# A change to a kernel

A Trainium2 kernel in raw Bass. Each change is traced through the code before it is run; then its result is given, and at the end why.

## The inputs

The reference program's inputs, by name, type and shape:

~~~text
x: float32 [3125, 128]
src: int32 [53125]
dst: int32 [53125]
edge_attr_32: float32 [53125, 32]
L0_gnn_W: float32 [128, 128]
L0_gnn_att: float32 [256]
L0_gnn_bias: float32 [128]
L1_gnn_Wq: float32 [128, 128]
L1_gnn_bq: float32 [128]
L1_gnn_Wk: float32 [128, 128]
L1_gnn_bk: float32 [128]
L1_gnn_Wv: float32 [128, 128]
L1_gnn_bv: float32 [128]
L1_gnn_We: float32 [32, 8]
L1_gnn_be: float32 [8]
L1_gnn_Wo: float32 [128, 128]
L1_gnn_bo: float32 [128]
L1_gnn_gamma: float32 [128]
L1_gnn_beta: float32 [128]
~~~

## The kernel

This version passes the check below. Parts that the changes do not touch are left out, as marked.

~~~python
from contextlib import ExitStack
import concourse.bass as bass
from concourse import mybir
F32 = mybir.dt.float32
BF16 = mybir.dt.bfloat16
I32 = mybir.dt.int32
ALU = mybir.AluOpType
ACT = mybir.ActivationFunctionType
AX = mybir.AxisListType
NODES, EDGES, F, ED, H = 3125, 53125, 128, 32, 8
DH = F // H
P = 128
BN = 125
BLOCKS = NODES // BN
TILES = -(-EDGES // P)
FULL = EDGES // P
REST = EDGES - FULL * P
GV = P // H
GROUPS = -(-(TILES + BLOCKS - 1) // GV)
VISITS = GROUPS * GV
USED = TILES + BLOCKS - 1
LASTQ = -(-(USED - (GROUPS - 1) * GV) // (P // 32))
QUARTERS = 4 * (GROUPS - 1) + LASTQ
SUMMED = QUARTERS * 4
UNROLL = 3
QV = 4
# ... lines 27 to 31 left out
W1 = 2 * F
ROW = 2 * P + 2
ATTR_C = 16
AG = -(-TILES // ATTR_C)
# ... lines 36 to 39 left out
CHUNKS = [(s, min(3, BLOCKS - s)) for s in range(0, BLOCKS, 3)]
PAIRS = -(-BLOCKS // 2)
FOURS = -(-BLOCKS // 4)
NORM_CHUNKS = 3
KV_BEHIND = 3
# ... lines 45 to 50 left out
def gnn_kernel(nc, x, src, dst, edge_attr, w0, att, bias0, wq, bq, wk, bk, wv, bv, we, be, wo, bo, gamma,
# ... lines 52 to 55 left out
    def sem(name):
        return ctx.enter_context(nc.semaphore(name))
    def wait(eng, s, value):
        if not isinstance(value, int) or value > 0:
            if isinstance(s, Signal):
                eng.wait_ge(s.s, s.base + value)
            else:
                eng.wait_ge(s, value)
    with ctx:
        edge_rows = nc.dram_tensor("edge_rows", (TILES + 1, ROW), I32, kind="Internal").ap()
        bias_rows = nc.dram_tensor("bias_rows", (TILES + 1, P * H), F32, kind="Internal").ap()
        attr_tail = nc.dram_tensor("attr_tail", (AG * ATTR_C, ED), F32, kind="Internal").ap()
        lid_rows = nc.dram_tensor("lid_rows", (VISITS, P), BF16, kind="Internal").ap()
        table0 = nc.dram_tensor("table0", (NODES, W0), F32, kind="Internal").ap()
        table1 = nc.dram_tensor("table1", (NODES, W1), F32, kind="Internal").ap()
        xs = sb("xs", [BN, BLOCKS, F])
        hn = sb("hn", [BN, BLOCKS, F])
        h0b = sb("h0b", [P, VISITS * H])
        h0 = h0b[0:BN, 0:BLOCKS * W0].rearrange("p (b f) -> p b f", f=W0)
        ebias = h0b[:, 0:VISITS * H].rearrange("p (v h) -> p v h", h=H)
        nd = sb("nd", [BN, BLOCKS, 2 * H])
        nd3 = sb("nd3", [BN, BLOCKS, 3, 2 * H], BF16)
        acc = sb("acc", [BN, BLOCKS, H * SLOT])
        qe = sb("qe", [P, VISITS * H])
        eb_nat = qe[:, 0:VISITS * H]
        q_sb = qe[0:BN, 0:BLOCKS * F].rearrange("p (b f) -> p b f", f=F)
        G = sb("G", [P, UNROLL, GV, W1])
        kv = G[0:BN, :, :, :].rearrange("p u v f -> p (u v f)")[:, 0:BLOCKS * W1].rearrange(
            "p (b f) -> p b f", f=W1)
        work = G[0:BN, :, :, :].rearrange("p u v f -> p (u v f)")[:, 0:BLOCKS * F].rearrange(
            "p (b f) -> p b f", f=F)
        work2 = G[0:BN, :, :, :].rearrange("p u v f -> p (u v f)")[:, BLOCKS * F:2 * BLOCKS * F].rearrange(
# ... lines 88 to 92 left out
        S = sb("S", [P, UNROLL, GV, BN])
# ... lines 94 to 97 left out
        prod = sb("prod", [P, UNROLL, QV * F])
        attr_in = prod
# ... lines 100 to 117 left out
        HT_all = S_flat[:, 0:BLOCKS * BN]
        dst_nat, before_, below, cuts, lid_v, cmpb, iota_i, lid_b_ = views(S_flat, 0, (
            (TILES // QV, (QV * P,), I32), (TILES // QV, (2 * (BLOCKS - 1), QV), F32), (TILES // QV, (2, BLOCKS - 1), F32),
            (VP, (7, BLOCKS - 1), F32), (VP, (VK, P), F32), (VP, (3 * VK, BLOCKS - 1), F32), (P, (P,), I32),
# ... lines 122 to 125 left out
        nst_, rows_f = views(PV[:, :, :, :].rearrange("p v h k -> p (v h k)"), 0, (
            (BN, (6, BLOCKS * H), F32), (VP, (VK, ROW), F32)))
        nst = nst_.rearrange("p k (b h) -> p k b h", h=H)
        pen = sb("pen", [P, GROUPS, P + 1], BF16)
# ... lines 130 to 132 left out
        first_lid = sb("first_lid", [H, GROUPS])
# ... lines 134 to 156 left out
        thr_row = sb("thr_row", [P, BLOCKS - 1])
        thr_i = sb("thr_i", [P, BLOCKS - 1], I32)
# ... lines 159 to 161 left out
        ones_b = sb("ones_b", [P, BN], BF16)
        lid_ring = sb("lid_ring", [32 * (UNROLL - 1) + 1, GV * P], BF16)
        headmask = sb("headmask", [P, H])
        Vsel = sb("Vsel", [P, GV])
        HselT = sb("HselT", [H, GV, H])
        Hsel = sb("Hsel", [P, H])
        E0 = sb("E0", [P, H])
        pad_i = sb("pad_i", [1, 2, P + 2], I32)
        FL = sb("FL", [TILES // QV, 2, QV])
        vstat = sb("vstat", [VP, 10, VK])
        tidx = sb("tidx", [VP, VK], I32)
        chain_b = sb("chain_b", [VP, 2, VK, H])
        w0n = sb("w0n", [F, F])
        attc = sb("attc", [P, 2])
        attblk = sb("attblk", [P, 2 * H])
        WA = sb("WA", [P, F + 2 * H])
        Wqkv = sb("Wqkv", [P, 3 * F])
        Wo = sb("Wo", [P, F])
        WeBD = sb("WeBD", [P, QV, H])
        rowv = sb("rowv", [BN, 7, F])
        be_r = sb("be_r", [P, H])
        st = sb("st", [BN, 6, BLOCKS])
# ... lines 184 to 189 stand in the diff
        ms = bank[4:6]
        sT = bank[6]
        sm = bank[7]
        s_dst, s_w0, s_w, s_er, s_bz, s_acc0, s_eps = (sem(n) for n in (
            "dst_in", "first_weights_in", "weights_in", "edge_rows_out", "bias_pad_out", "sums_cleared", "eps_set"))
        s_x = [sem(f"x_in{k}") for k in range(len(X_PARTS))]
        s_tail = sem("attr_tail_out")
        s_r = sem("rows_of_weights_in")
        s_attr = [sem(f"attr_in{k}") for k in range(UNROLL)]
        s_rows = sem("rows_in")
        s_const = sem("constants")
        s_pool = sem("pool_done")
        s_v = sem("vector_done")
        s_fl, s_cuts = sem("tiles_below"), sem("tiles_below_summed")
        s_tidx, s_rowsf, s_vlid = sem("tile_index"), sem("rows_as_float"), sem("visit_ids")
        s_lidb, s_lidout = sem("row_ids"), sem("row_ids_out")
        s_lid = [sem(f"row_ids_in{u}") for u in range(UNROLL)]
        s_vt, s_vte = sem("visit_transposes"), sem("visit_copies")
        s_pent, s_pene = sem("pen_spread"), sem("pen_copied")
        s_penfree = sem("pen_bank_free")
        s_idx0 = sem("first_indices")
        s_watt, s_wps, s_wc = sem("att_blocks"), sem("weights_products"), sem("weights_ready")
        s_tab = [sem("table0_out"), sem("table1_out")]
# ... lines 213 to 218 stand in the diff
        LOOP_SEMS = dict(S_ready=QUARTERS, distances=QUARTERS, t_done=QUARTERS, st_ready=QUARTERS, expanded=QUARTERS, qk_done=0,
                         score_parts=GROUPS, scores_ready=GROUPS, es_ready=GROUPS, scoreT=GROUPS, esT_ready=GROUPS,
                         smax_ready=GROUPS, edge_scans=2 * GROUPS, rh_ready=GROUPS, hop1=GROUPS, x_done=GROUPS,
                         carry=GROUPS, u_done=GROUPS, hop2=GROUPS, cc_mul=GROUPS, cc_done=GROUPS, f_done=GROUPS,
                         m_done=GROUPS, dd_ready=2 * GROUPS, p_ready=GROUPS, ps_ready=GROUPS, pT=GROUPS, pcols=GROUPS,
                         pv_ready=QUARTERS, mm_done=SUMMED, acc_added=SUMMED, df=2 * GROUPS, r8_ready=GROUPS,
                         ohf_ready=GROUPS, al_mm=GROUPS, al_ready=GROUPS, rescaled=GROUPS,
                         pcur_ready=GROUPS, rows_added=BLOCKS)
        loop_sem = {k: sem(k) for k in LOOP_SEMS}
        class Layer:
            def __init__(self, n):
                self.sem = {k: sem(f"{k}_{n}") for k in NODE_SEMS} | loop_sem
                self.base = {k: (n == 1) * v for k, v in LOOP_SEMS.items()}
            def __getitem__(self, k):
                return Signal(self.sem[k], self.base.get(k, 0))
        L = [Layer(0), Layer(1)]
        s_gath = [[sem(f"gathered_{u}_{j}") for j in range(GV // QV)] for u in range(UNROLL)]
        a_T, a_Te, a_mm, a_out = sem("attrT_ps"), sem("attrT"), sem("bias_mm"), sem("bias_sb")
        s_fin_on, s_fT, s_fTe, s_fo, s_fh = (sem(n) for n in ("mean_msgs", "msgsT_ps", "msgsT", "projected", "projected_used"))
        NODE_SEMS = NODE_SEMS[:6]
        F_ = Layer("f")
        block = ctx.enter_context(nc.Block())
        def quarters(g):
            return 0 if g < 0 or g >= GROUPS else LASTQ if g == GROUPS - 1 else 4
        def gathered(n, u, j, i):
            rounds = sum(j < quarters(g) for g in range(u, GROUPS, UNROLL))
            return 16 * QV * (i + 1 + n * rounds)
        def node_bank(k):
            return (ex + ms)[k % 4]
        def run_groups(step, behind=2):
            for g in range(GROUPS + behind):
                step(g, g % UNROLL, g // UNROLL, quarters(g), 0 < g <= GROUPS, quarters(g - 2))
        def has_attr(g, new):
            return new > 0 and not (isinstance(g, int) and g >= AG)
        def attr_done(q):
            return min(q + 1, AG) if isinstance(q, int) else q + 1
        @block.sync
        def _(sp):
            x_v = x.rearrange("(b p) f -> p b f", p=BN)
            def load_x(k):
                b0, b1 = CHUNKS[X_PARTS[k][0]][0], sum(CHUNKS[X_PARTS[k][1] - 1])
# ... lines 260 to 275 left out
            for k, w in enumerate((wq, wk, wv)):
                sp.dma_start(Wqkv[:, F * k:F * k + F], w).then_inc(s_w, 16)
# ... lines 278 to 282 left out
            sp.dma_start(attr_tail[m:AG * ATTR_C, :], ones[0:AG * ATTR_C - m, 0:ED]).then_inc(s_tail, 16)
# ... lines 284 to 296 left out
            sp.wait_ge(s_penfree, -(-GROUPS // 3))
            def step(g, u, i, new, mid, old):
# ... lines 299 to 303 left out
                to = attr_in[:, u, :]
                for lo, hi in ((0, 112), (112, 127)):
                    sp.dma_start(to[lo:hi, :],
                                 bass.AP(tensor=edge_attr.tensor, offset=lo * TILES * ED + g * (ATTR_C * ED),
                                         ap=[[TILES * ED, hi - lo], [1, ATTR_C * ED]])).then_inc(s_attr[u], 16)
                sp.dma_start(to[127:128, :], bass.AP(tensor=attr_tail.tensor, offset=g * (ATTR_C * ED),
                                                     ap=[[ATTR_C * ED, 1], [1, ATTR_C * ED]])).then_inc(s_attr[u], 16)
            run_groups(step, behind=0)
            sp.wait_ge(a_out, AG)
# ... lines 313 to 315 left out
            for p in range(PAIRS):
                b = slice(2 * p, min(2 * p + 2, BLOCKS))
                wait(sp, s_kvb, p + 1)
                for lo, hi in NODE_PARTS:
                    sp.dma_start(table1_v[lo:hi, b, :], kv[lo:hi, b, :]).then_inc(s_tab[1], 16)
# ... lines 321 to 332 left out
        def _(pool):
            n = [0]
            Rep4 = Rep.rearrange("p r (v h) -> p r v h", h=H)
            def then(ins):
                n[0] += 1
                ins.then_inc(s_pool, 1)
                pool.wait_ge(s_pool, n[0])
            then(pool.memset(dst_nat[96:TILES // QV, :], NODES - 1))
            pool.memset(pad_i[0:1, 0, 0:P], 0).then_inc(s_pool, 1)
            pool.memset(pad_i[0:1, 0, P:P + 2], -1).then_inc(s_pool, 1)
            pool.memset(pad_i[0:1, 1, :], PAD_DST).then_inc(s_pool, 1)
            n[0] += 3
            then(pool.memset(ones[:, :], 1.0))
            pool.sem_inc(s_const, 1)
            pool.memset(ident[:, :], 0.0).then_inc(s_pool, 1)
            pool.memset(HselT[:, :, :], 0.0).then_inc(s_pool, 1)
            pool.memset(Rep, 0.0).then_inc(s_pool, 1)
            n[0] += 3
            then(pool.memset(E0[:, :], 0.0))
            pool.iota(iota_i[:, :], pattern=[[1, P]], base=0, channel_multiplier=0).then_inc(s_pool, 1)
            pool.iota(thr_i[:, :], pattern=[[BN, BLOCKS - 1]], base=BN, channel_multiplier=0).then_inc(s_pool, 1)
            pool.iota(vcol_i[:, :], pattern=[[VP, VK]], base=0, channel_multiplier=1).then_inc(s_pool, 1)
# ... lines 355 to 359 left out
            pool.sem_inc(s_const, 1)
# ... lines 361 to 369 left out
            pool.sem_inc(s_const, 1)
# ... lines 371 to 375 left out
            for k, b in enumerate((bias0, bq, bk, bv, bo, gamma, beta)):
                pool.dma_start(rowv[:, k, :], b.rearrange("(a f) -> a f", a=1).to_broadcast([BN, F])).then_inc(s_r, 16)
            pool.dma_start(be_r[:, :], be.rearrange("(a f) -> a f", a=1).to_broadcast([P, H])).then_inc(s_r, 16)
            pool.wait_ge(s_v, 1)
# ... lines 380 to 405 left out
                        wait(pool, s["t_done"], 4 * q + 3)
                        wait(pool, s["mm_done"], GV * r + 8)
                    if v == 12:
                        wait(pool, s["expanded"], 4 * q + 3)
                        wait(pool, s["t_done"], 4 * q + 4)
                        wait(pool, s["mm_done"], GV * r + 12)
            def gathers(n, table, w):
                s = L[n]
                for g in range(GROUPS):
                    u = g % UNROLL
                    for j in range(quarters(g)):
                        if n == 1 and g == UNROLL - 1 and j == 0:
                            pool.wait_ge(s_ebt, VK * H)
                        wait(pool, s["pv_ready"], 4 * (g - UNROLL) + j + 1)
                        for v in range(QV * j, QV * j + QV):
                            pace(n, g, v)
                            pool.indirect_dma_start(
                                G[:, u, v, 0:w], None, table,
                                bass.IndirectOffsetOnAxis(ap=idx_all[:, g * GV + v:g * GV + v + 1], axis=0)
                            ).then_inc(s_gath[u][j], 16)
            pool.wait_ge(s_idx0, 1)
            pool.wait_ge(s_tab[0], 32 * len(CHUNKS))
# ... lines 428 to 433 stand in the diff
                                        bass.IndirectOffsetOnAxis(ap=tidx[:, k:k + 1], axis=0)).then_inc(s_ebin, 16)
            wait(pool, L[1]["halves"], len(CHUNKS))
            pool.memset(acc[:, :, :], 0.0).then_inc(s_acc0, 1)
            pool.wait_ge(s_tab[1], 32 * PAIRS)
            gathers(1, table1, W1)
        @block.scalar
        def _(act):
            act.dma_start(w0n[:, :], w0).then_inc(s_w0, 16)
            for k in range(2):
                act.dma_start(attc[:, k:k + 1], att.rearrange("(t p a) -> t p a", p=P, a=1)[k]).then_inc(s_w0, 16)
            act.dma_start(edge_rows[0:FULL, 0:P], src[0:FULL * P].rearrange("(t c) -> t c", c=P)).then_inc(s_er, 16)
            act.dma_start(edge_rows[1:FULL, P:ROW],
                          bass.AP(tensor=dst.tensor, offset=P - 1, ap=[[P, FULL - 1], [1, P + 2]])).then_inc(s_er, 16)
            act.wait_ge(s_const, 1)
            act.dma_start(edge_rows[0:1, P + 1:ROW], dst[0:P + 1].rearrange("(a c) -> a c", a=1)).then_inc(s_er, 16)
            act.dma_start(edge_rows[FULL:FULL + 1, 0:REST], src[FULL * P:EDGES].rearrange("(a c) -> a c", a=1)).then_inc(s_er, 16)
            act.dma_start(edge_rows[FULL:FULL + 1, P:P + 1 + REST],
                         dst[FULL * P - 1:EDGES].rearrange("(a c) -> a c", a=1)).then_inc(s_er, 16)
            act.dma_start(edge_rows[0:1, P:P + 1], pad_i[0:1, 0, P:P + 1]).then_inc(s_er, 16)
            act.dma_start(edge_rows[FULL:FULL + 1, REST:P], pad_i[0:1, 0, 0:P - REST]).then_inc(s_er, 16)
            act.dma_start(edge_rows[FULL + 1:FULL + 2, 0:P], pad_i[0:1, 0, 0:P]).then_inc(s_er, 16)
            act.dma_start(edge_rows[FULL:FULL + 1, P + 1 + REST:ROW], pad_i[0:1, 1, 0:P + 1 - REST]).then_inc(s_er, 16)
# ... lines 456 to 459 left out
            act.activation(WA[:, 0:F], sm[:, 0:F], ACT.Copy).then_inc(s_wc, 1)
            act.activation(WA[:, F:F + 2 * H], sm[:, F:F + 2 * H], ACT.Copy).then_inc(s_wc, 1)
# ... lines 462 to 465 left out
            def normalised(s, c, to, source, func):
                wait(act, s["scales"], c + 1)
                b0, nb = CHUNKS[c]
                for b in range(b0, b0 + nb):
                    last = act.activation(to[:, b, :], source[:, b, :], func, bias=st[:, 1, b:b + 1], scale=st[:, 5, b:b + 1])
                last.then_inc(s.sem["hn"], 1)
            def features0(n):
                b0, nb = CHUNKS[n]
                wait(act, L[0]["feat"], n + 1)
                got = ex[n % 2][0:BN, 0:nb * (F + 2 * H)].rearrange("p (b f) -> p b f", b=nb)
                act.activation(h0[:, b0:b0 + nb, :], got[:, :, 0:W0], ACT.Copy).then_inc(L[0].sem["feat_out"], 1)
                act.activation(nd[:, b0:b0 + nb, 0:H], got[:, :, W0:W0 + H], ACT.Copy).then_inc(L[0].sem["feat_done"], 1)
# ... lines 478 to 485 left out
            act.activation(idx_all[:, 0:VISITS], tp[0][:, 0:VISITS], ACT.Copy).then_inc(s_vte, 1)
            act.activation(lid[:, :], tp[1][:, 0:VISITS], ACT.Copy).then_inc(s_vte, 1)
            act.wait_ge(s_vte, 2)
            act.sem_inc(s_idx0, 1)
            act.wait_ge(s_vt, 3)
            for k, w in enumerate((H * SLOT, F, 3 * 2 * H)):
                act.activation(offs[k], ex[0][0:1, 0:VISITS], ACT.Copy, scale=float(w)).then_inc(s_vte, 1)
            act.wait_ge(s_vt, 4)
            for k in range(2):
                to = chain_pen[:, k, :].rearrange("p (g v) -> p g v", v=GV)
                act.activation(to[:, :, ::-1] if k else to, bank[4 + k][0:H, 0:VISITS].rearrange("p (g v) -> p g v", v=GV),
                               ACT.Copy, scale=BIG).then_inc(s_vte, 1)
            act.wait_ge(s_vt, 5)
            act.activation(first_lid[:, :], sm[0:H, 256:256 + GROUPS], ACT.Copy).then_inc(s_vte, 1)
            for c in range(-(-GROUPS // 3)):
                ng = min(3, GROUPS - 3 * c)
                act.wait_ge(s_pent, c + 1)
                wait(act, s_penfree, c - 1)
                act.activation(prod[:, c % 2, 0:ng * (P + 2)], ms[c % 2][:, 0:ng * (P + 2)], ACT.Copy,
                               scale=BIG).then_inc(s_pene, 1)
            def layer(n):
# ... lines 507 to 517 left out
                def evac(g, j):
                    wait(act, s["t_done"], 4 * g + j + 1)
                    wait(act, s["expanded"], 4 * (g - 1) + j + 1)
                    act.activation(ST[:, QV * j:QV * j + QV, :], tp[j % 2][0:BN, :].rearrange("p (v e) -> p v e", v=QV),
                                   ACT.Copy).then_inc(s.sem["st_ready"], 1)
                def step(g, u, i, new, mid, old):
# ... lines 524 to 526 left out
                    if mid and n == 0:
                        wait(act, s["scoreT"], q + 1)
                        wait(act, s["dd_ready"], 2 * q)
                        act.activation(esT[:, :], sT[:, P:2 * P], ACT.Copy).then_inc(s.sem["esT_ready"], 1)
# ... lines 531 to 547 left out
                    if n == 0 and mid and q < AG:
                        wait(act, a_mm, q + 1)
                        act.activation(eb_nat[:, bass.ds(q * (ATTR_C * H), ATTR_C * H)], sm[:, 256:256 + ATTR_C * H],
                                       ACT.Copy).then_inc(a_out, 1)
                    if new:
                        if n == 0 and has_attr(g, new):
                            wait(act, a_T, g + 1)
                            wait(act, a_mm, g)
                            act.activation(attrT[:, :], tp[0][:, :], ACT.Copy).then_inc(a_Te, 1)
                    if mid:
                        wait(act, s["al_mm"], q + 1)
                        wait(act, s["rescaled"], q)
                        act.activation(AL[:, :], sm[0:BN, 128:128 + H], ACT.Exp).then_inc(s.sem["al_ready"], 1)
                    if new:
                        wait(act, s["m_done"], g - UNROLL + 1)
                        if n == 0:
                            wait(act, s["ps_ready"], g - UNROLL + 1)
                        act.activation(pcur[:, u, :], pen_f[:, bass.ds(g * (P + 1), P + 1)], ACT.Copy).then_inc(s.sem["pcur_ready"], 1)
                    if n and quarters(g + 1):
                        one_hot(g + 1, following, 1)
                    if mid:
                        wait(act, s["pT"], q + 1)
                        wait(act, s["mm_done"], GV * q)
                        act.activation(PV[:, :, :, DH:DH + k].rearrange("p v h k -> p (v h) k"),
                                       sT[:, 2 * P:(2 + k) * P].rearrange("p (k c) -> p c k", k=k), ACT.Copy).then_inc(s.sem["pcols"], 1)
                run_groups(step)
# ... lines 574 to 587 stand in the diff
            act.wait_ge(s_qmm, FOURS)
            layer(1)
            def msgs_transposed(n):
                act.wait_ge(s_fT, n + 1)
                wait(act, s_fo, n - 1)
                nb = CHUNKS[n][1]
                act.activation(HT[:, n % 2, 0:nb * BN], tp[n % 2][:, 0:nb * BN], ACT.Copy).then_inc(s_fTe, 1)
            for k in range(len(CHUNKS) + 3):
                if k < len(CHUNKS):
                    msgs_transposed(k)
                if 0 <= k - 2 < len(CHUNKS):
                    spread(F_, k - 2)
                if 0 <= k - 3:
                    normalised(F_, k - 3, work, hn, ACT.Identity)
        @block.tensor
        def _(pe):
            regs = [pe.alloc_register(f"pe_off{k}") for k in range(GV)]
            t4 = TILES // QV
            pe.wait_ge(s_fl, 1)
            pe.matmul(bank[2][0:VP, 0:2 * (BLOCKS - 1)], ones[0:t4, 0:VP], below[:, :, :].rearrange("p w b -> p (w b)"),
                      start=True, stop=True).then_inc(s_cuts, 1)
            pe.wait_ge(s_watt, 1)
# ... lines 610 to 618 left out
            def features(n):
# ... lines 620 to 625 left out
                last.then_inc(L[0].sem["feat"], 1)
# ... lines 627 to 651 left out
            pe.matmul(sm[0:H, 256:256 + GROUPS], E0[:, :], lid[:, 0:VISITS:GV], start=True, stop=True).then_inc(s_vt, 1)
            pe.wait_ge(s_const, 3)
            pe.wait_ge(s_vte, 7)
            for c in range(-(-GROUPS // 3)):
                wait(pe, s_pene, c - 1)
                for g in range(3 * c, min(3 * c + 3, GROUPS)):
# ... lines 658 to 661 left out
            def layer(n):
# ... lines 663 to 665 left out
                def spread_ids(g, u, i, j):
# ... lines 667 to 671 left out
                    pe.matmul(tp[j % 2][0:BN, :], ones_b[32 * u:32 * u + 1, :], lid_ring[32 * u:32 * u + 1, j * QV * P:(j + 1) * QV * P],
# ... lines 673 to 679 left out
                def expand(g, j):
# ... lines 681 to 685 left out
                    for k in range(QV):
                        v = QV * j + k
                        off = pe.snap(regs[v], min_val=0, max_val=(BLOCKS - 1) * width)
# ... lines 689 to 705 left out
                def step(g, u, i, new, mid, old):
# ... lines 707 to 757 left out
                    if n == 0 and mid and q < AG:
# ... lines 759 to 763 left out
                        last.then_inc(a_mm, 1)
# ... lines 765 to 785 left out
                            last = pe.transpose(tp[0][:, k * P:k * P + P], attr_in[:, u, k * P:k * P + P], ident[:, :])
                        last.then_inc(a_T, 1)
                    if mid:
                        wait(pe, s["p_ready"], q + 1)
                        if n == 0:
                            wait(pe, s["ps_ready"], q + 1)
                            pe.transpose(sT[:, 3 * P:4 * P], PS[:, :], ident[:, :])
                        pe.transpose(sT[:, 2 * P:3 * P], EP[:, 0, :], ident[:, :]).then_inc(s.sem["pT"], 1)
                        wait(pe, s["r8_ready"], q + 1)
                        wait(pe, s["ohf_ready"], q + 1)
                        if n == 0:
                            wait(pe, a_out, attr_done(q))
                        pe.matmul(sm[0:BN, 128:128 + H], OHF[:, :], R8[:, :], start=True, stop=True).then_inc(s.sem["al_mm"], 1)
                    if 2 * old > 7:
                        sums(g, u, 7)
                run_groups(step)
            pe.wait_ge(s_w, 16 * 4)
            pe.wait_ge(s_r, 16 * 12)
            wait(pe, L[0]["feat_done"], len(CHUNKS) + 1)
            layer(0)
            def keys_values(n):
                b0, nb = CHUNKS[n]
                wait(pe, L[1]["hT"], n + 1)
# ... lines 809 to 816 stand in the diff
                    keys_values(n - 1)
            keys_values(len(CHUNKS) - 1)
            for i in range(FOURS):
                wait(pe, s_kvb, max(p + 1 for p in range(PAIRS) if p % 4 == i % 4))
                wait(pe, s_q, i - 3)
                for b in range(4 * i, min(4 * i + 4, BLOCKS)):
                    last = pe.matmul(node_bank(i)[0:BN, (b % 4) * F:(b % 4 + 1) * F], HT_all[:, b * BN:b * BN + BN],
                                     Wqkv[:, 0:F], start=True, stop=True)
                last.then_inc(s_qmm, 1)
            wait(pe, L[1]["hT"], len(CHUNKS))
            pe.wait_ge(s_ebin, 16 * VK)
            for h in range(H):
                wait(pe, s_ebe, h - 1)
                for k in range(VK):
                    pe.transpose(tp[h % 2][:, VP * k:VP * k + VP], bias_v[:, k, :, h], ident[0:VP, 0:VP]).then_inc(s_ebt, 1)
            pe.wait_ge(s_ebe, H)
            pe.wait_ge(s_q, FOURS)
            layer(1)
            def projected(n):
                b0, nb = CHUNKS[n]
                pe.wait_ge(s_fTe, n + 1)
                wait(pe, s_fh, n - 1)
# ... lines 839 to 852 left out
        def _(ve):
            n_v = [0]
            def then(ins):
                n_v[0] += 1
                ins.then_inc(s_v, 1)
                ve.wait_ge(s_v, n_v[0])
            regs = [ve.alloc_register(f"ve_off{k}") for k in range(GV)]
            ve.memset(WeBD[:, :, :], 0.0).then_inc(s_v, 1)
            ve.memset(D[:, :, :, :], LOW).then_inc(s_v, 1)
            n_v[0] += 2
            ve.memset(eps[:, :], 1e-5).then_inc(s_eps, 1)
            nb_ = BLOCKS - 1
            t4 = TILES // QV
            ve.wait_ge(s_const, 2)
            ve.tensor_copy(thr_row[:, :], thr_i[:, :]).then_inc(s_v, 1)
            n_v[0] += 1
            ve.memset(ones_b[:, :], 1.0).then_inc(s_v, 1)
            n_v[0] += 1
# ... lines 871 to 873 left out
            then(ve.tensor_tensor(before_.rearrange("p (w b) k -> p w b k", w=2),
                                  FL[:, :, :].unsqueeze(2).to_broadcast([t4, 2, nb_, QV]),
                                  thr_row[0:t4, :].unsqueeze(1).unsqueeze(3).to_broadcast([t4, 2, nb_, QV]), ALU.is_lt))
            ve.tensor_reduce(below.rearrange("p w b -> p (w b)"), before_, AX.X, ALU.add).then_inc(s_fl, 1)
            ve.tensor_scalar(vstat[:, 0, :], vcol[:, :], FAR, None, op0=ALU.subtract).then_inc(s_v, 1)
            ve.memset(cuts[:, 6, :], 0.0).then_inc(s_v, 1)
            ve.tensor_copy(iota_n[:, :], iota_i[:, :]).then_inc(s_v, 1)
            n_v[0] += 3
            ve.wait_ge(s_v, n_v[0])
# ... lines 883 to 885 left out
            then(ve.tensor_tensor(inside, first_in, last_in, ALU.subtract))
# ... lines 887 to 889 left out
            def visits_by_cut(to, limit, cut, op):
                then(ve.tensor_tensor(cmpb[:, VK * to:VK * to + VK, :], cut.unsqueeze(1).to_broadcast([VP, VK, nb_]),
                                      limit.unsqueeze(2).to_broadcast([VP, VK, nb_]), op))
            visits_by_cut(0, vstat[:, 0, :], visit, ALU.is_le)
            then(ve.tensor_reduce(vstat[:, 1, :], cmpb[:, 0:VK, :], AX.X, ALU.add))
            then(ve.tensor_tensor(vstat[:, 2, :], vcol[:, :], vstat[:, 1, :], ALU.subtract))
# ... lines 896 to 898 left out
            for k in range(2):
                ve.tensor_scalar(attblk[:, k * H:k * H + H], headmask[:, :], attc[:, k:k + 1], None, op0=ALU.mult).then_inc(s_v, 1)
            n_v[0] += 2
            ve.wait_ge(s_v, n_v[0])
            ve.sem_inc(s_watt, 1)
# ... lines 904 to 923 left out
            def transposed0(n):
                wait(ve, L[0]["hT_ps"], n + 1)
                wait(ve, L[0]["feat"], n - 1)
                nb = CHUNKS[n][1]
                ve.tensor_copy(HT[:, n % 2, 0:nb * BN], tp[n % 2][:, 0:nb * BN]).then_inc(L[0].sem["hT"], 1)
            def visit_blocks():
                then(ve.tensor_scalar(vstat[:, 3, :], vstat[:, 2, :], float(TILES), None, op0=ALU.min))
                then(ve.tensor_scalar(vstat[:, 4, :], vstat[:, 3, :], FAR, None, op0=ALU.subtract))
                visits_by_cut(1, vstat[:, 3, :], first_in, ALU.is_le)
                visits_by_cut(2, vstat[:, 4, :], tile, ALU.is_lt)
                ve.tensor_reduce(vstat[:, 5, :], cmpb[:, VK:2 * VK, :], AX.X, ALU.add).then_inc(s_v, 1)
                n_v[0] += 1
                then(ve.tensor_reduce(vstat[:, 6, :], cmpb[:, 2 * VK:3 * VK, :], AX.X, ALU.add))
                then(ve.tensor_tensor(vstat[:, 1, :], vstat[:, 1, :], vstat[:, 5, :], ALU.add))
                then(ve.tensor_tensor(vstat[:, 1, :], vstat[:, 1, :], vstat[:, 6, :], ALU.subtract))
                then(ve.tensor_scalar(vstat[:, 5, :], vstat[:, 1, :], float(BLOCKS - 1), None, op0=ALU.min))
                then(ve.tensor_scalar(vstat[:, 6, :], vstat[:, 5, :], float(BN), None, op0=ALU.mult))
            def visit_rows():
# ... lines 942 to 944 left out
                ve.tensor_tensor(vstat[:, 7, :], rows_f[:, :, P], rows_f[:, :, 2 * P], ALU.subtract).then_inc(s_v, 1)
                ve.tensor_tensor(vstat[:, 8, :], rows_f[:, :, P + 1], rows_f[:, :, 2 * P + 1], ALU.subtract).then_inc(s_v, 1)
                n_v[0] += 2
                then(ve.tensor_tensor(lid_v[:, :, :], rows_f[:, :, P + 1:2 * P + 1],
                                      vstat[:, 6, :].unsqueeze(2).to_broadcast([VP, VK, P]), ALU.subtract))
                then(ve.tensor_copy(chain_b[:, :, :, :].rearrange("p m k h -> p (m k) h"),
                                    vstat[:, 7:9, :].rearrange("p m k -> p (m k)").unsqueeze(2).to_broadcast([VP, 2 * VK, H])))
                ve.sem_inc(s_vlid, 1)
# ... lines 953 to 971 left out
            wait(ve, L[0]["feat_done"], len(CHUNKS))
            then(ve.tensor_tensor(nst[:, 0, :, :], h0[:, :, F:W0], nd[:, :, 0:H], ALU.add))
            ve.scalar_tensor_tensor(nd[:, :, H:2 * H], nst[:, 0, :, :], SLOPE, nst[:, 0, :, :], op0=ALU.mult,
                                    op1=ALU.max).then_inc(s_v, 1)
            n_v[0] += 1
            ve.wait_ge(s_v, n_v[0])
            then(ve.tensor_copy(nd3[:, :, 0, :], nd[:, :, :]))
            then(ve.tensor_tensor(nd[:, :, :], nd[:, :, :], nd3[:, :, 0, :], ALU.subtract))
            then(ve.tensor_copy(nd3[:, :, 1, :], nd[:, :, :]))
            then(ve.tensor_tensor(nd[:, :, :], nd[:, :, :], nd3[:, :, 1, :], ALU.subtract))
            ve.tensor_copy(nd3[:, :, 2, :], nd[:, :, :]).then_inc(L[0].sem["feat_done"], 1)
            ve.wait_ge(s_w, 16 * 4)
            ve.wait_ge(s_r, 16 * 12)
            ve.tensor_reduce(Hsel[:, :], ident[:, :].rearrange("p (v h) -> p h v", h=H), AX.X, ALU.add).then_inc(s_v, 1)
            ve.tensor_scalar(Wqkv[:, 0:F], Wqkv[:, 0:F], DH ** -0.5, None, op0=ALU.mult).then_inc(s_v, 1)
            n_v[0] += 2
            then(ve.tensor_scalar(rowv[:, 1, :], rowv[:, 1, :], DH ** -0.5, None, op0=ALU.mult))
            for c in range(-(-GROUPS // 3)):
                ng = min(3, GROUPS - 3 * c)
                ve.wait_ge(s_pene, c + 1)
                d = prod[:, c % 2, 0:ng * (P + 2)].rearrange("p (g e) -> p g e", g=ng)
                ve.tensor_tensor(pen[:, 3 * c:3 * c + ng, :], d[:, :, 0:P + 1], d[:, :, 1:P + 2], ALU.subtract).then_inc(s_penfree, 1)
            ve.wait_ge(s_penfree, -(-GROUPS // 3))
            ve.wait_ge(s_vte, 8)
            ve.wait_ge(s_bz, 16)
            def layer(n):
                s = L[n]
                k = 2 - n
                acc_f = acc[:, :, :].rearrange("p b f -> p (b f)")
                def step(g, u, i, new, mid, old):
                    q, r = g - 1, g - 2
                    uq, ur = (u + 2) % UNROLL, (u + 1) % UNROLL
                    score = sT[:, 0:P] if n else smax[:, :]
                    p0 = pcur[:, uq, 0:P]
                    p1 = pcur[:, uq, 1:P + 1]
                    d, e = D[:, uq, :, :], D[:, u, :, :]
                    off = []
                    def load_offsets(k):
                        if old:
                            half = regs[k * GV // 2:(k + 1) * GV // 2]
                            ve.load(half, offs[0][:, bass.ds(r * GV + k * (GV // 2), GV // 2)])
                            off.extend(ve.snap(x, min_val=0, max_val=(BLOCKS - 1) * H * SLOT) for x in half)
                    def node_rows(j):
                        if j >= new or n == 1:
                            return
                        wait(ve, s["t_done"], 4 * g + j + 1)
                        wait(ve, s["expanded"], 4 * (g - 1) + j + 1)
                        ve.tensor_scalar(ST_b[:, QV * j:QV * j + QV, :],
                                         tp[j % 2][0:BN, :].rearrange("p (v e) -> p v e", v=QV), node, None,
                                         op0=ALU.is_equal).then_inc(s.sem["st_ready"], 1)
                    def qk_product(j):
# ... lines 1023 to 1027 left out
                        ve.tensor_tensor(prod[:, j % 2, :].rearrange("p (v f) -> p v f", v=QV),
                                         ex[j % 2][:, :].rearrange("p (v f) -> p v f", v=QV),
                                         G[:, u, QV * j:QV * j + QV, 0:F], ALU.mult).then_inc(s.sem["qk_done"], 1)
                    def qk_sum(j):
# ... lines 1032 to 1035 left out
                        ve.tensor_reduce(raw[:, QV * j:QV * j + QV, :].rearrange("p v h -> p (v h)"),
                                         prod[:, j % 2, :].rearrange("p (c d) -> p c d", d=DH), AX.X,
# ... lines 1038 to 1049 left out
                    def add_rows():
                        if not mid or (isinstance(g, int) and q >= BLOCKS):
                            return
                        for to, row in ((xs, 0),) if n == 0 else ((hn, 4), (xs, 6)):
                            block = to[:, :, :].rearrange("p b f -> p (b f)")[:, bass.ds(q * F, F)]
                            ve.tensor_tensor(block, block, rowv[:, row, :], ALU.add).then_inc(s.sem["rows_added"], 1)
# ... lines 1056 to 1094 left out
                    def edge_maxima():
# ... lines 1096 to 1099 left out
                        ve.tensor_tensor(RH[:, :, :], Vsel[:, :].unsqueeze(1).to_broadcast([P, 2, GV]),
                                         FR[:, :, P - 1:P].to_broadcast([P, 2, GV]), ALU.mult).then_inc(s.sem["rh_ready"], 1)
# ... lines 1102 to 1116 left out
                    def outer_maxima():
# ... lines 1118 to 1121 left out
                        ve.tensor_tensor(CCM[:, :, :], sm[:, 64:64 + 2 * GV].rearrange("p (k v) -> p k v", k=2),
                                         Vsel[:, :].unsqueeze(1).to_broadcast([P, 2, GV]), ALU.mult).then_inc(s.sem["cc_mul"], 1)
# ... lines 1124 to 1143 left out
                    def differences():
# ... lines 1145 to 1148 left out
                        if n == 0:
                            ve.tensor_tensor(DD[:, 1, :], esT[:, :], MM[:, :], ALU.subtract).then_inc(s.sem["dd_ready"], 1)
                        ve.tensor_tensor(DD[:, 0, :], sT[:, 0:P], MM[:, :], ALU.subtract).then_inc(s.sem["dd_ready"], 1)
                        wait(ve, s["al_mm"], q)
                        wait(ve, s["r8_ready"], q)
                        ve.tensor_tensor(DF[:, 0:1], CC[0:H, 0:1], MM[0:H, 0:1], ALU.subtract).then_inc(s.sem["df"], 1)
# ... lines 1155 to 1172 left out
                    def weigh(j):
                        if j >= old:
                            return
                        wait(ve, s["pcols"], r + 1)
                        wait(ve, s["mm_done"], GV * r)
                        c0 = F if n else 0
                        rows = G[:, ur, QV * j:QV * j + QV, c0:c0 + F].rearrange("p v (h d) -> p v h d", h=H)
                        ve.tensor_tensor(PV[:, QV * j:QV * j + QV, :, 0:DH], rows,
                                         PV[:, QV * j:QV * j + QV, :, DH:DH + 1].to_broadcast([P, QV, H, DH]), ALU.mult).then_inc(s.sem["pv_ready"], 1)
                    def rescale():
                        if not old:
                            return
                        wait(ve, s["al_ready"], r + 1)
                        wait(ve, s["acc_added"], GV * r)
                        a = acc_f[:, bass.ds(off[0], H * SLOT)].rearrange("p (h k) -> p h k", h=H)
                        ve.tensor_tensor(a, a, AL[:, :].unsqueeze(2).to_broadcast([BN, H, SLOT]), ALU.mult).then_inc(s.sem["rescaled"], 1)
                    def add(v):
                        if v >= old * QV:
                            return
                        if v == 0:
                            wait(ve, s["rescaled"], r + 1)
                        if v % 2 == 0:
                            wait(ve, s["mm_done"], GV * r + v + 2)
                        wait(ve, s["acc_added"], GV * r + v)
                        a = acc_f[:, bass.ds(off[v], H * SLOT)]
                        o = ms[v % 4 // 2][0:BN, (v % 2) * 256:(v % 2) * 256 + H * SLOT]
                        ve.tensor_tensor(a, a, o, ALU.add).then_inc(s.sem["acc_added"], 1)
                    node_rows(0)
                    load_offsets(0)
                    weigh(0)
                    node_rows(1)
                    load_offsets(1)
                    loop_max()
                    weigh(1)
                    edge_scans()
                    rescale()
                    edge_maxima()
                    node_rows(2)
                    add(0)
                    visit_scans()
                    add(1)
                    carry()
                    node_rows(3)
                    add(2)
                    weigh(2)
                    outer_maxima()
                    add(3)
                    outer_columns()
                    add(4)
                    forward_maxima()
                    add(5)
                    node_maxima()
# ... lines 1225 to 1255 left out
            accs = acc[:, :, :].rearrange("p b (h k) -> p b h k", h=H)
            lsum, pself = accs[:, :, :, DH], accs[:, :, :, DH + 1]
            def flat(t):
                return t.rearrange("p b (h d) -> p b h d", d=DH)
            accm = accs[:, :, :, 0:DH]
            def part_of(k):
                last = CHUNKS[min(k + NORM_CHUNKS, len(CHUNKS)) - 1]
                return slice(CHUNKS[k][0], last[0] + last[1])
            def loop_norms(b):
                then(ve.tensor_tensor(nst[:, 0, b, :], lsum[:, b, :], pself[:, b, :], ALU.add))
                ve.scalar_tensor_tensor(nst[:, 2, b, :], nst[:, 0, b, :], 0.0, pself[:, b, :], op0=ALU.is_equal,
                                        op1=ALU.add).then_inc(s_v, 1)
                n_v[0] += 1
                then(ve.scalar_tensor_tensor(nst[:, 3, b, :], nst[:, 0, b, :], 0.0, nst[:, 0, b, :], op0=ALU.is_equal,
                                             op1=ALU.add))
                then(ve.reciprocal(nst[:, 4, b, :], nst[:, 3, b, :]))
            wait(ve, L[0]["rows_added"], BLOCKS)
            def residuals(c):
                b0, nb = CHUNKS[c]
                b = slice(b0, b0 + nb)
                wide = [BN, nb, H, DH]
                then(ve.tensor_tensor(flat(hn[:, b, :]), flat(h0[:, b, 0:F]), nst[:, 2, b, :].unsqueeze(3).to_broadcast(wide), ALU.mult))
# ... lines 1278 to 1291 stand in the diff
                    residuals(k)
                    halves_of(L[1], k, xs)
                if 0 <= k - 1 < len(CHUNKS):
                    inverses(L[1], k - 1)
                if k < len(CHUNKS):
# ... lines 1297 to 1307 stand in the diff
                ve.wait_ge(s_qmm, i + 1)
                ve.tensor_tensor(q_sb[:, 4 * i:4 * i + nb, :], node_bank(i)[0:BN, 0:nb * F].rearrange("p (b f) -> p b f", b=nb),
                                 rowv[:, 1, :].unsqueeze(1).to_broadcast([BN, nb, F]), ALU.add).then_inc(s_q, 1)
            ve.wait_ge(s_q, FOURS)
            then(ve.memset(D[:, :, :, :], LOW))
            wait(ve, L[1]["hT"], len(CHUNKS))
            ve.wait_ge(s_acc0, 2)
            ve.wait_ge(s_ebe, H)
            layer(1)
            wait(ve, L[1]["rows_added"], 2 * BLOCKS)
            def messages(c):
                b0, nb = CHUNKS[c]
                b = slice(b0, b0 + nb)
                if c % NORM_CHUNKS == 0:
                    p = part_of(c)
                    then(ve.tensor_scalar(nst[:, 0, p, :], lsum[:, p, :], 1e-8, None, op0=ALU.add))
                    then(ve.reciprocal(nst[:, 1, p, :], nst[:, 0, p, :]))
                ve.tensor_tensor(flat(work2[:, b, :]), accm[:, b, :, :], nst[:, 1, b, :].unsqueeze(3).to_broadcast([BN, nb, H, DH]),
                                 ALU.mult).then_inc(s_fin_on, 1)
            def outcome(c):
                b0, nb = CHUNKS[c]
                b = slice(b0, b0 + nb)
                wait(ve, F_["hn"], c + 1)
                ve.tensor_tensor(work[:, b, :], work[:, b, :], rowv[:, 5, :].unsqueeze(1).to_broadcast([BN, nb, F]),
# ... lines 1332 to 1374 left out
~~~

## The check

Each version is built for the chip and then run in the instruction-level simulator with its race detector on. The run must end, and the outputs must be finite and agree with the reference within bounds. A version can fail by a data race, a semaphore race, a deadlock, NaN or inf, wrong values, a read of memory that it has not written, or a refusal by the build. The simulator fills memory that was never written with NaN and refuses most reads of bytes that still belong to an earlier tile.

## Change 1, to the kernel above

~~~diff
--- before.py
+++ after.py
@@ -184,6 +184,9 @@
         halves = sb("halves", [BN, BLOCKS, 6])
         mv = sb("mv", [BN, BLOCKS, 2])
         eps = sb("eps", [BN, 2])
+        bias3 = prod[0:96, 2, 0:F].bitcast(BF16)
+        bias_hi = prod[0:96, 0, 0:F].bitcast(BF16)
+        bias_rest = prod[0:96, 1, 0:W1]
         bank = [ctx.enter_context(nc.psum_tensor(f"bank{i}", [P, 512], F32)) for i in range(8)]
         tp = bank[0:2]
         ex = bank[2:4]
@@ -213,6 +216,7 @@
         s_ebout, s_ebin, s_ebt, s_ebe = sem("bias_rows_out"), sem("bias_rows_in"), sem("bias_transposed"), sem("bias_copied")
         s_ebfin = sem("bias_complete")
         s_out = sem("out_written")
+        s_bias3 = sem("bias_parts")
         s_kvb, s_qmm, s_q, s_gain, s_res = (sem(n) for n in (
             "keys_values_complete", "queries_projected", "queries_complete", "gain_applied", "result"))
         NODE_SEMS = ("halves", "xc", "std", "inverse", "scales", "hn", "hT_ps", "hT", "feat", "feat_out", "feat_done")
@@ -428,6 +432,18 @@
             gathers(0, table0, W0)
             pool.wait_ge(s_ebout, 16)
             pool.wait_ge(s_bz, 16)
+            kv_rows = rowv[0:96, 2:4, :].rearrange("p k f -> p (k f)")
+            then(pool.memset(bias3[:, :], 0.0))
+            then(pool.tensor_copy(bias_hi, kv_rows))
+            pool.tensor_copy(bias3[0:1, :], bias_hi[0:1, :]).then_inc(s_pool, 1)
+            n[0] += 1
+            then(pool.tensor_tensor(bias_rest, kv_rows, bias_hi, ALU.subtract))
+            then(pool.tensor_copy(bias_hi, bias_rest))
+            pool.tensor_copy(bias3[32:33, :], bias_hi[32:33, :]).then_inc(s_pool, 1)
+            n[0] += 1
+            then(pool.tensor_tensor(bias_rest, bias_rest, bias_hi, ALU.subtract))
+            then(pool.tensor_copy(bias3[64:65, :], bias_rest[64:65, :]))
+            pool.sem_inc(s_bias3, 1)
             wait(pool, L[0]["pv_ready"], 4 * (GROUPS - 1))
             for k in range(VK):
                 pool.indirect_dma_start(bias_v[:, k, :, :].rearrange("p e h -> p (e h)"), None, bias_rows,
@@ -574,14 +590,25 @@
             act.wait_ge(s_penfree, -(-GROUPS // 3))
             act.wait_ge(s_lidout, 16)
             layer(0)
-            for k in range(len(CHUNKS) + 1):
+            def keys_values(p):
+                nb = min(2, BLOCKS - 2 * p)
+                wait(act, L[1]["feat"], 2 * p + nb)
+                act.activation(kv[:, 2 * p:2 * p + nb, :], node_bank(p)[0:BN, 0:nb * 2 * F].rearrange("p (b f) -> p b f", b=nb),
+                               ACT.Copy).then_inc(s_kvb, 1)
+            copied = 0
+            for k in range(len(CHUNKS) + KV_BEHIND):
                 if k < len(CHUNKS):
                     spread(L[1], k)
-                if k:
+                if 0 < k <= len(CHUNKS):
                     normalised(L[1], k - 1, hn, xs, ACT.Relu)
                     b0, nb = CHUNKS[k - 1]
                     wait(act, L[1]["hT_ps"], k)
                     act.activation(HT_all[:, b0 * BN:(b0 + nb) * BN], tp[(k - 1) % 2][:, 0:nb * BN], ACT.Copy).then_inc(L[1].sem["hT"], 1)
+                if 0 <= k - KV_BEHIND:
+                    ready = sum(CHUNKS[k - KV_BEHIND])
+                    while 2 * copied < ready and (2 * copied + 2 <= ready or ready == BLOCKS):
+                        keys_values(copied)
+                        copied += 1
             for h in range(H):
                 act.wait_ge(s_ebt, VK * (h + 1))
                 act.activation(ebias[:, :, h], tp[h % 2][:, 0:VISITS], ACT.Identity, bias=be_r[:, h:h + 1]).then_inc(s_ebe, 1)
@@ -809,8 +836,10 @@
                 for b in range(b0, b0 + nb):
                     if b % 2 == 0:
                         wait(pe, s_kvb, b // 2 - 3)
-                    pe.matmul(node_bank(b // 2)[0:BN, (b % 2) * 2 * F:(b % 2 + 1) * 2 * F], HT_all[:, b * BN:b * BN + BN],
-                              Wqkv[:, F:3 * F], start=True, stop=True).then_inc(L[1].sem["feat"], 1)
+                    to = node_bank(b // 2)[0:BN, (b % 2) * 2 * F:(b % 2 + 1) * 2 * F]
+                    pe.matmul(to, HT_all[:, b * BN:b * BN + BN], Wqkv[:, F:3 * F], start=True, stop=False)
+                    pe.matmul(to, ones_b[0:96, :], bias3[:, :], start=False, stop=True).then_inc(L[1].sem["feat"], 1)
+            pe.wait_ge(s_bias3, 1)
             for n, (b0, nb) in enumerate(CHUNKS):
                 transposes(L[1], n, b0, nb)
                 if n:
@@ -1278,14 +1307,7 @@
                 then(ve.tensor_tensor(flat(hn[:, b, :]), flat(hn[:, b, :]), accm[:, b, :, :], ALU.add))
                 then(ve.tensor_tensor(flat(hn[:, b, :]), flat(hn[:, b, :]), nst[:, 4, b, :].unsqueeze(3).to_broadcast(wide), ALU.mult))
                 then(ve.tensor_tensor(xs[:, b, :], hn[:, b, :], xs[:, b, :], ALU.add))
-            def keys_values(p):
-                nb = min(2, BLOCKS - 2 * p)
-                wait(ve, L[1]["feat"], 2 * p + nb)
-                ve.tensor_tensor(kv[:, 2 * p:2 * p + nb, :], node_bank(p)[0:BN, 0:nb * 2 * F].rearrange("p (b f) -> p b f", b=nb),
-                                 rowv[:, 2:4, :].rearrange("p k f -> p (k f)").unsqueeze(1).to_broadcast([BN, nb, 2 * F]),
-                                 ALU.add).then_inc(s_kvb, 1)
-            copied = 0
-            for k in range(len(CHUNKS) + KV_BEHIND):
+            for k in range(len(CHUNKS) + 1):
                 if k < len(CHUNKS):
                     if k % NORM_CHUNKS == 0:
                         loop_norms(part_of(k))
@@ -1297,11 +1319,6 @@
                     moments(L[1], k)
                 if 0 <= k - 1 < len(CHUNKS):
                     shifts(L[1], k - 1)
-                if 0 <= k - KV_BEHIND:
-                    ready = sum(CHUNKS[k - KV_BEHIND])
-                    while 2 * copied < ready and (2 * copied + 2 <= ready or ready == BLOCKS):
-                        keys_values(copied)
-                        copied += 1
             ve.wait_ge(s_ebout, 16)
             for i in range(FOURS):
                 nb = min(4, BLOCKS - 4 * i)
~~~

### Trace

1. Hunks in order.
- Views: `bias3` (prod slot 2, 96 rows), `bias_hi` (slot 0) and `bias_rest` (slot 1). No new bytes.
- New semaphore `s_bias3`.
- GpSimd: after `gathers(0, ...)` it splits rows 2 and 3 of `rowv` into three bf16 rows at partitions 0, 32 and 64 of `bias3`.
- ScalarE: takes over `keys_values(p)` (banks 2 to 5 into `kv`, `s_kvb`), and its loop grows to len(CHUNKS)+3.
- TensorE: a second accumulating matmul per block; `feat` moves to it; a new wait on `s_bias3`.
- VectorE: loses `keys_values`; its loop shrinks to len(CHUNKS)+1.

2. Constants. TILES = 416, GROUPS = ceil(440/16) = 28, AG = 26, W1 = 256, 9 chunks (eight of 3 blocks, one of 1), PAIRS = 13, FOURS = 7.

3. Shapes. `prod` is [128, 3, 512] fp32. `prod[0:96, 2, 0:F].bitcast(BF16)` takes 512 bytes, 256 bf16 elements; `bias_hi` likewise; `bias_rest` is 256 fp32. `kv_rows` is [96, 256] out of rowv's 125 rows, and rows 2 and 3 are bk and bv in the load order `(bias0, bq, bk, bv, ...)`. Every GpSimd operand is in SBUF, which that engine needs, as it has no PSUM access. Single-row copies keep input and output on one partition (0, 32, 64), so no core crosses rows.

4. Are slots 0 to 2 of `prod` free when GpSimd writes? In layer 0 `attr_in = prod` is filled by SP and read by TensorE transposes for g < 26. Each transpose feeds `a_T`, `a_Te`, `a_mm`, then `a_out`. SP waits `a_out` 26 before the lines left out, where the named `s_ebout` DMA belongs, and GpSimd runs after `pool.wait_ge(s_ebout, 16)`. So the last fills, g = 23 in slot 2, g = 24 in slot 0 and g = 25 in slot 1, have been read. The earlier penalty use ends at `sp.wait_ge(s_penfree, ...)`, before the attribute loads. Whether a left-out line views `prod` again is not printed.

5. Who writes `rowv` rows 2 and 3, and does GpSimd wait for them? GpSimd issues those DMAs but shows no direct wait on `s_r` here. Inside `gathers(0)`, group 3 waits `pv_ready` 1, and VectorE produces that after `ve.wait_ge(s_r, 16 * 12)`. The order is transitive. VectorE's rescale touches row 1 only.

6. GpSimd hazards. The memset of `bias3` is waited for. The `bias_hi` copy is waited for. The copy into `bias3[0:1]` carries an increment and `n[0] += 1`; the next `then` waits for both it and the subtraction, so rewriting `bias_hi` does not overtake that read. The row 32 copy is covered in the same way by the second subtraction. `bias_rest` is updated in place elementwise. The row 64 copy is waited for, then `sem_inc(s_bias3, 1)`. A sequencer increment is not a completion signal in itself, but the wait just before it makes it one. The `n` of `gathers(n, ...)` is local, so `n[0]` is still the list.

7. Values. hi + middle + low gives nearly fp32 precision. The other 93 rows of `bias3` are zero and `ones_b` is 1.0 on all 128 rows, so the product adds each bias once. `ones_b` is written early on VectorE; the wait on `s_v` before `sem_inc(s_watt, 1)` orders it before TensorE.

8. Matmul rules. lhsT is [96, 125], rhs [96, 256], both bf16; output is 125 by 256 fp32, half a bank. Does a neighbour's start flag destroy a group? The Trainium skill's PSUM page says a first matmul clears the bits of the whole bank in the quadrants written, not data. Block b runs start=True, then start=False on the same columns with nothing between. Block b+1 then clears bits only after b's sum is complete. Between the two halves only `transposes` may run, which write the `tp` banks. For b = 0, 1, bank 2 ends with two complete sums. Matmuls complete in program order by the TensorE page, so `feat` on the second one covers both.

9. TensorE's wait on `s_bias3`: GpSimd needs `pv_ready` up to 98, `s_ebout` and `s_bz`, all products of layer 0 or earlier. TensorE reaches the wait after issuing layer 0. No cycle arises.

10. ScalarE loop by hand.
- k = 0: `spread(0)`.
- k = 1: `normalised(0)`, HT copy 1.
- k = 3: ready = 3, so `keys_values(0)` waits `feat` 2. TensorE gives `feat` 3 at its n = 1 after hT 1, set at k = 1, and transposes(1), whose rows came at k = 2.
- k = 4: ready = 6, pairs 1 and 2, `feat` 6; it needs hT 2 and hn 3, both done.
- k = 11: ready = 24 + 1 = 25 = BLOCKS. Pairs 0 to 11 were copied by k = 10 (ready 24), so pair 12 with nb = 1 waits `feat` 25.

Chunk 8's keys come after the TensorE loop and need hT 9, copied at k = 9. All 13 pairs are covered.

11. Bank reuse. TensorE before pair p waits `s_kvb` p - 3. For chunk 7 (b = 21 to 23) the new pair 11 needs 8 copies; by the end of k = 9 ready is 21, so 10 are done. ScalarE's `hT_ps` wait at k needs TensorE past keys_values(k-3), asking floor((3k-13)/2) copies, while floor((3k-9)/2) exist. No deadlock there.

12. Is ScalarE's write of `kv` ordered after layer 0's use of G? VectorE's `weigh` reads end in `pv_ready`, TensorE sums follow, VectorE's adds wait `mm_done`, and norms, scales, normalised rows and `feat` come later. `kv` spans 6400 elements of a row, slots 0 and 1 (4096 each). The next `bias_v` gather is guarded by group 26's release of slot 2 (`pv_ready` 108), so it appears to lie in slot 2, though its view is left out. SP reads `kv` after `s_kvb`; `gathers(1)` waits `s_tab[1]`.

13. Waits lost on VectorE: its `feat` waits. The query copy still waits `s_qmm`, and TensorE issues those matmuls only after `s_kvb` up to 13. That chain also carries `s_bias3` and the last `bias3` reads into layer 1, where `qk_product` rewrites prod slots 0 and 1. `q_sb` keeps `s_ebout`. VectorE's shortened loop still reaches `shifts(8)` and `inverses(8)` at k = 9.

14. After its loop ScalarE waits `s_ebt`. TensorE reaches those transposes once queries are done, which need `s_kvb` (already supplied) and VectorE's `s_q`; VectorE is not waiting on ScalarE there.

15. Weighing. No fault appears on the printed lines. The riskiest new access is GpSimd's overwrite of `prod` while layer 0 may still run; it is closed by `pool.wait_ge(s_ebout, 16)` behind `sp.wait_ge(a_out, AG)`. Left over are views in left-out lines and the builder's view of the bitcast operand. The forecast is a pass.

Verdict before the run: it passes the check (chance of passing: 83 in 100).

### Result

The version failed with a data race.

~~~text
RaceCondition: Serialization hazard (Pool instruction with Q7 core 2 reading SBUF partitions 32-47 then Pool instruction with Q7 core 0 reading SBUF partitions 32-47): the earlier instruction completes at semaphore $214 >= 640 and engine Pool has only waited for $214 >= 576 when the current instruction issues; two Q7 cores both reading, or both writing, the same 16 SBUF partitions at the same time can corrupt data and hang the Pool engine (seen on trn2 hardware). Make the Pool engine wait for the earlier instruction's completion before it issues the current one.
Earlier instruction:
I-2004 :  PL DMACopy out=[dt.float32@G_set+768:[[12288, 128], [1, 136]]] in=[dt.float32@table0_set:[[136, 3125], [1, 136]], dt.int32@idx_all_set+435:[[448, 128], [1, 1]], R[Pool_last_index_2002]] queue=qPoolDynamic mode=Copy oob_is_err=True cce_op=AluOpType.bypass single_packet=False ant_dge_precooked=False  update:S[gathered_0_0]+=16
Current instruction:
I-2031 :  PL TensorCopy wait:S[pool_done]>=25 out=[dt.bfloat16@prod_set+100352:[[3072, 1], [1, 256]]] in=[dt.bfloat16@prod_set+98304:[[3072, 1], [1, 256]]]  update:S[pool_done]++1
~~~

## Trying a fix

Core 2 of gather I-2004 reads index partitions 32-47 while core 0 of copy I-2031, into `bias3[32:33]`, reads 32-47, because cores count from the operand's start partition. Index 435 is 27*16+3: group 27, quarter 0, the tenth round of `gathered_0_0`, so 640. The last printed `pv_ready` wait in `gathers` is 4*24+2 = 98, ending in group 24: nine rounds, 576. `s_ebout` and `s_bz` do not cover the rest. The added copies at partitions 32 and 64 set this off. Pool must wait for every gather, so full `s_gath` counts are used. The same slip follows the row 32 copy: the unwaited copy's core 0 can meet core 2 of the next 96-row subtraction. It needs `then`.

~~~diff
--- before.py
+++ after.py
@@ -433,4 +433,7 @@
             pool.wait_ge(s_ebout, 16)
             pool.wait_ge(s_bz, 16)
+            for u in range(UNROLL):
+                for j in range(GV // QV):
+                    pool.wait_ge(s_gath[u][j], gathered(1, u, j, -1))
             kv_rows = rowv[0:96, 2:4, :].rearrange("p k f -> p (k f)")
             then(pool.memset(bias3[:, :], 0.0))
@@ -440,6 +443,5 @@
             then(pool.tensor_tensor(bias_rest, kv_rows, bias_hi, ALU.subtract))
             then(pool.tensor_copy(bias_hi, bias_rest))
-            pool.tensor_copy(bias3[32:33, :], bias_hi[32:33, :]).then_inc(s_pool, 1)
-            n[0] += 1
+            then(pool.tensor_copy(bias3[32:33, :], bias_hi[32:33, :]))
             then(pool.tensor_tensor(bias_rest, bias_rest, bias_hi, ALU.subtract))
             then(pool.tensor_copy(bias3[64:65, :], bias_rest[64:65, :]))
~~~

`gathered(1, u, j, -1)` is 16*QV times the layer 0 rounds: 640 for u = 0, j = 0 or 1, otherwise 576. Every issued gather is then complete before the first copy, and layer 1 increments come after these waits. Gathers finish without Pool's next instruction, so no cycle arises. The row 32 copy now ends before the subtraction. The remaining risk is a fault hidden so far: left-out views of `prod`, or the 96-row mixed-dtype accumulation. Chance of passing: 72 in 100.

The patched version passed the check.

The run confirms the full `s_gath` waits and the `then` together; neither hunk ran alone, nor the patched version on a chip. It cures the fault: Pool itself waits for the gathers' completion, and the split stays on Pool. It gives up the overlap of the steps that start at partition 0 with the last gathers; waits placed just before the copy into `bias3[32:33, :]` would keep more of it, though that form was not run.

## Why change 1 failed

The race message gives the rule that decides: two Q7 cores may not both read, or both write, the same 16 partitions unless Pool has waited for the earlier instruction. In a Pool compute instruction the cores are counted from the operand's start partition. Before the change, the operands of Pool's printed instructions after `gathers(0, table0, W0)` start at partition 0 wherever their views are printed, so they keep the gathers' core map; the view `bias_v` is left out. The hazard is real on trn2: a chip could get corrupted data or a hung Pool engine.

The trace in hindsight. Step 3 went wrong: "Single-row copies keep input and output on one partition (0, 32, 64), so no core crosses rows." It took the map 16k to 16k+15 as fixed, which holds only for a start at 0. Step 6 then tested the split only against its own `s_pool` waits, not against the gathers before it. Its sentence "The row 32 copy is covered in the same way by the second subtraction" also passes over a hazard of the same kind inside the split, which the patched version mends with `then`.

The printed code gave the rest. `gathers` leaves its DMAs on `s_gath` with no printed wait on those semaphores by Pool. Step 9 even found `pv_ready` up to 98, which is 4 * 24 + 2. As a count of weighed quarters, that wait by itself reaches only two quarters into group 24. What `s_ebout` adds through other engines rests partly on left-out lines, but the message shows that the tenth round of `gathered_0_0`, which is group 27's, was unconfirmed.

Step 15's "No fault appears on the printed lines" is false too, since the split's own row 32 hazard stands there in full. The step also named the wrong access: no fault in the reuse of `prod` shows on the printed lines, and the danger was the start partition of a Pool operand. The arithmetic of step 10 recounts correctly.

To carry over. When compute is put on Pool with an operand that does not start at partition 0, map the Q7 cores from each start partition. Check that Pool has waited, directly or through another engine, for the completion of every Pool instruction before or after which a different core would read, or write, the same 16 partitions. That takes in indirect gathers, to their full count, and the compute instructions next to the new one.
